# A change to a kernel

A Trainium2 kernel in raw Bass. Each change is traced through the code before it is run; then its result is given, and at the end why.

## The inputs

From the reference program:

~~~python
kernel_name = 'mk_gnn_resnorm_d4_gnn_r8_d339b7'
~~~

The reference program's inputs, by name, type and shape:

~~~text
x: float32 [6250, 128]
src: int32 [106250]
dst: int32 [106250]
edge_type_4: int32 [106250]
edge_weight1: float32 [106250, 1]
node_type_3: int32 [6250]
L0_gnn_W: float32 [128, 128]
L0_gnn_W_self: float32 [128, 128]
L0_gnn_a_in: float32 [4, 64]
L0_gnn_a_out: float32 [4, 64]
L0_gnn_bias: float32 [128]
L0_gnn_ln_gamma: float32 [128]
L0_gnn_ln_beta: float32 [128]
L1_gnn_W_in: float32 [3, 128, 128]
L1_gnn_b_in: float32 [3, 128]
L1_gnn_Wk: float32 [2, 3, 128, 128]
L1_gnn_bk: float32 [2, 3, 128]
L1_gnn_Wq: float32 [2, 3, 128, 128]
L1_gnn_bq: float32 [2, 3, 128]
L1_gnn_Wv: float32 [2, 3, 128, 128]
L1_gnn_bv: float32 [2, 3, 128]
L1_gnn_Wa: float32 [2, 3, 128, 128]
L1_gnn_ba: float32 [2, 3, 128]
L1_gnn_a_rel: float32 [2, 4, 4, 32, 32]
L1_gnn_m_rel: float32 [2, 4, 4, 32, 32]
L1_gnn_mu: float32 [2, 4, 4]
L1_gnn_skip: float32 [2, 3]
L2_gnn_W: float32 [128, 128]
L2_gnn_b: float32 [128]
L3_gnn_edge_w: float32 [1, 128]
L3_gnn_edge_b: float32 [128]
L3_gnn_w1: float32 [128, 128]
L3_gnn_b1: float32 [128]
L3_gnn_w2: float32 [128, 128]
L3_gnn_b2: float32 [128]
L3_gnn_res_w: float32 [128, 128]
L3_gnn_res_b: float32 [128]
L3_gnn_eps: float32 [1]
L3_gnn_gamma: float32 [128]
L3_gnn_beta: float32 [128]
~~~

## The kernel

This version passes the check below. Parts that the changes do not touch are left out, as marked.

~~~python
from contextlib import ExitStack
import concourse.bass as bass
from concourse import mybir
P = 128
N = 6250
E = 106250
D = 128
H = 4
HD = D // H
R = 4
T = 3
NB = -(-N // P)
NP = NB * P
EC = -(-E // (P * 16)) * 16
assert P * EC >= E
CH = 8
GT = 7
assert NB % GT == 0
NCH = EC // CH
IB = 4
HB = 4
FB = 4
LB = 4
CB = 3
assert NCH % IB == 0
CK = 16
NCK = EC // CK
GR = 4
SJ = 16
SN = CK // SJ
QH = 8
# ... lines 32 to 37 stand in the diff
ACT = mybir.ActivationFunctionType
AX = mybir.AxisListType
F32 = mybir.dt.float32
BF16 = mybir.dt.bfloat16
I32 = mybir.dt.int32
U32 = mybir.dt.uint32
ds = bass.ds
class Space:
    def __init__(self, nc, tag):
        self.nc, self.tag, self.ctx, self.sems = nc, tag, ExitStack(), []
    def __enter__(self):
        self.ctx.__enter__()
        return self
    def __exit__(self, *a):
        self.ctx.__exit__(*a)
        if a[0] is None:
            self.nc.clear_and_free_semaphores(self.sems)
            self.nc.all_engine_barrier()
    def sb(self, name, shape, dt=F32):
        return self.ctx.enter_context(self.nc.sbuf_tensor(f"{self.tag}_{name}", shape, dt))
    def ps(self, name, shape, dt=F32):
        return self.ctx.enter_context(self.nc.psum_tensor(f"{self.tag}_{name}", shape, dt))
    def sem(self, name):
        self.sems.append(self.nc.alloc_semaphore(f"{self.tag}_{name}"))
        return self.sems[-1]
    def block(self):
        return self.ctx.enter_context(self.nc.Block())
class Passed:
    def __init__(self, pool, sem):
        self.pool, self.sem = pool, sem
    def __call__(self):
        self.pool.sem_inc(self.sem, 1)
class Chain:
    def __init__(self, eng, sem):
        self.eng, self.sem, self.n = eng, sem, 0
# ... lines 73 to 95 left out
def rows(dram):
    return dram.rearrange("(n p) w -> p n w", p=P)
def rows_of(dram, n, count):
    return dram[n * P:(n + count) * P, :].rearrange("(n p) w -> p n w", p=P)
# ... lines 100 to 107 left out
def load_inputs(nc, g, a):
    with Space(nc, "ld") as s:
# ... lines 110 to 112 left out
        types = s.sb("types", [P, NB], I32)
# ... lines 114 to 118 left out
        cut = s.sb("cut", [P, NB, CH + 1], BF16)
# ... lines 120 to 128 left out
        def split(line, by):
            return line.rearrange("(o b c) -> o b c", o=1, b=by)
        @block.sync
        def _(sp):
# ... lines 133 to 141 left out
            with nc.allow_non_contiguous_dma(reason="one word a node, once"):
                sp.dma_start(types[:, 0:NB - 1], a.node_type[0:(NB - 1) * P].rearrange("(n p) -> p n", p=P)).then_inc(loaded, 16)
                sp.dma_start(types[0:last, NB - 1:NB],
# ... lines 145 to 173 left out
        def _(v):
            link = Chain(v, chain)
            link(v.memset(keys[:, 2, :], 0))
            link(v.memset(types[:, :], 0))
            v.memset(weights[:, :], 0.0)
            link(v.memset(keys[:, 0:2, :], NP - 1))
# ... lines 180 to 202 left out
            for t in range(T):
                v.tensor_scalar(g.TM[:, :, t], types[:, :], float(t), None, ALU.is_equal)
# ... lines 205 to 225 left out
def offsets(v, link, g, k, totals, earlier, summed, tot, end, has):
# ... lines 227 to 229 left out
    link(v.tensor_tensor(tot, end, tot, ALU.subtract))
# ... lines 231 to 236 left out
    link(v.tensor_tensor(tot, g.START[:, k, :], g.dummy[:, :], ALU.subtract))
    link(v.tensor_tensor(tot, tot, has, ALU.mult))
    link(v.tensor_tensor(g.STARTI[:, k, :], tot, g.dummy[:, :], ALU.add))
def count_keys(nc, g, k, tag):
    with Space(nc, tag) as s:
        low, high, counted = s.sem("low"), s.sem("high"), s.sem("counted")
# ... lines 243 to 259 left out
        def _(sp):
            for n, key in enumerate((1, 0)):
# ... lines 262 to 267 left out
        def _(act):
            for n in (0, 1):
                act.wait_ge(across, n + 1)
                act.activation(lows[:, n, 0:even, :].rearrange("p q w -> p (q w)"), px[:, n, 0:even * P], ACT.Copy)
                act.activation(lows[0:EC - even * P, n, even, :], px[0:EC - even * P, n, even * P:(even + 1) * P],
                               ACT.Copy).then_inc(lows_ok, 1)
        @block.vector
        def _(v):
            v.memset(zero[:, :], 0.0).then_inc(zeroed, 1)
            for c in range(NCH):
                if c >= 2:
                    v.wait_ge(counted, c - 1)
                compare(v, olo[:, c % 2, :, :], g.iota_b[:, :], digit_chunk(g, k, c, 0)).then_inc(low, 1)
# ... lines 281 to 286 left out
        def _(pe):
            pe.wait_ge(zeroed, 1)
            pe.matmul(pc[:, 0:NB], zero[:, :], zero[:, 0:NB], start=True, stop=False, skip_group_check=True)
            for c in range(NCH):
                pe.wait_ge(low, c + 1)
# ... lines 292 to 296 left out
                if c in (8, 16):
                    n = c // 8 - 1
                    for q, (start, z) in enumerate(wide):
# ... lines 300 to 323 left out
def table_part(v, link, g, b, k, pb, i):
# ... lines 325 to 353 left out
    elif i == 7:
        link(v.tensor_scalar(small[:, 2:3], small[:, 2:3], -1.0, g.head[:, 0:1], ALU.add, ALU.subtract))
# ... lines 356 to 362 left out
    elif i == 9:
        link(v.tensor_scalar(small[:, 5:6], small[:, 4:5], g.idle[:, 0:1], None, ALU.subtract))
# ... lines 365 to 396 left out
def place_edges(nc, g, k, slots, tag, blank=(), count=None, project=None):
    with Space(nc, tag) as s:
# ... lines 399 to 404 left out
        cleared, zeroed, waited = s.sem("cleared"), s.sem("zeroed"), s.sem("waited")
        olo = s.sb("olo", [P, 2, CH, P], BF16)
        ohi = s.sb("ohi", [P, HB, CH, NB], BF16)
        low = s.sb("low", [P, LB, CH, P], BF16)
# ... lines 409 to 421 left out
            zrow = s.sb("zrow", [P, EC * 4])
        if count is not None:
            more, counted, chain, summed = s.sem("more"), s.sem("counted"), s.sem("chain"), s.sem("summed")
            clo = s.sb("clo", [P, CB, CH, P], BF16)
            chi = s.sb("chi", [P, CB, CH, NB], BF16)
            zero = s.sb("zero", [P, P], BF16)
            tot = s.sb("tot", [P, NB])
            end = s.sb("end", [P, NB])
            has = s.sb("has", [P, NB])
            pc = s.ps("pc", [P, 512])
        if project is not None:
            a, table, done_k, done_slots, starts = project
            b_ = Tables(s)
            x_ok = [s.sem(f"x_ok{b}") for b in (0, 1)]
            x_zero, loaded, gathered, across, typed, masks_out = (s.sem(x) for x in (
                "x_zero", "loaded", "gathered", "across", "typed", "masks_out"))
            x_turned, x_copied, made, scored, evac, packed = (s.sem(x) for x in (
                "x_turned", "x_copied", "made", "scored", "evac", "packed"))
# ... lines 440 to 446 stand in the diff
            xs = s.sb("xs", [P, 2, GT, D])
            xt = s.sb("xt", [P, 2, P])
            ht = s.sb("ht", [P, 2, P])
            row = s.sb("row", [P, 2, W0])
            first = s.sb("first", [P, H])
            p1 = s.ps("p1", [P, 512])
            p2 = s.ps("p2", [P, 512])
        block = s.block()
        TAB0 = 6
        @block.sync
        def _(sp):
            sp.wait_ge(zeroed, 2 if blank else 1)
            sp.dma_start(slots[0:1, :], edge[:, :]).then_inc(cleared, 16)
            n = 1
            for dst, w, whole in blank:
                step = EC * 4 // w
                body = dst[0:P * EC, :].rearrange("(p c) w -> p c w", p=P)
                for c in range(0, EC if whole else 0, step):
                    z = min(step, EC - c)
                    sp.dma_start(body[:, c:c + z, :], zrow[:, 0:z * w].rearrange("p (c w) -> p c w", w=w)).then_inc(cleared, 16)
                    n += 1
                sp.dma_start(dst[P * EC:P * EC + 1, :], zrow[0:1, 0:w]).then_inc(cleared, 16)
                n += 1
                spare = dst[P * EC + 1:dst.shape[0], :].rearrange("(n p) w -> p n w", p=P)
                for c in range(0, spare.shape[1], step):
                    z = min(step, spare.shape[1] - c)
                    sp.dma_start(spare[:, c:c + z, :], zrow[:, 0:z * w].rearrange("p (c w) -> p c w", w=w)).then_inc(cleared, 16)
                    n += 1
            if project is not None:
# ... lines 476 to 478 left out
                        sp.wait_ge(x_turned, (G - 1) * GT)
                    if G < NB // GT - 1:
                        sp.dma_start(xs[:, G % 2, :, :], a.x[G * GT * P:(G + 1) * GT * P, :].rearrange("(n p) w -> p n w", p=P)
                                     ).then_inc(x_ok[G % 2], 16)
                    else:
                        sp.wait_ge(x_zero, 1)
                        sp.dma_start(xs[:, G % 2, 0:GT - 1, :],
                                     a.x[G * GT * P:(NB - 1) * P, :].rearrange("(n p) w -> p n w", p=P)).then_inc(x_ok[G % 2], 16)
                        sp.dma_start(xs[0:N - (NB - 1) * P, G % 2, GT - 1, :], a.x[(NB - 1) * P:N, :]).then_inc(x_ok[G % 2], 16)
                tiles(0)
                sp.dma_start(W[:, 0, :], a.W).then_inc(loaded, 16)
                sp.dma_start(W[:, 1, :], a.W_self).then_inc(loaded, 16)
                sp.wait_ge(gathered, 1)
                with nc.allow_non_contiguous_dma(reason="attention vectors into a block diagonal, once"):
                    for v_, vec in enumerate((a.a_in, a.a_out)):
                        for h in range(H):
                            for half in (0, 1):
                                col = (half * 2 + v_) * H + h
# ... lines 497 to 510 stand in the diff
                sp.wait_ge(stored[0], 16 * (NB - NB // 2))
                sp.wait_ge(stored[1], 16 * (NB // 2))
            sp.wait_ge(cleared, 16 * n)
        @block.vector
        def _(v):
            v.memset(edge[:, :], -1.0).then_inc(zeroed, 1)
            v.tensor_copy(seen[:, 1, :, CH], g.START[:, k, :]).then_inc(seen_ok, 1)
            if count is not None:
                v.memset(zero[:, :], 0.0).then_inc(more, 1)
                link = Chain(v, chain)
            if project is not None:
                link = Chain(v, b_.chain)
                v.memset(A[:, :], 0.0)
                v.tensor_copy(tmc[:, :, :].rearrange("p t n -> p n t"), g.TM[:, :, :]).then_inc(gathered, 1)
            def digits(c):
                if c >= 2:
                    v.wait_ge(tally, c - 1)
# ... lines 528 to 578 left out
            for c in range(-3, NCH + 1):
# ... lines 580 to 596 left out
                if project is not None and 0 <= c - TAB0 < TABLE_PARTS:
                    table_part(v, link, g, b_, done_k, p1[:, 0:3 * P], c - TAB0)
        @block.tensor
        def _(pe):
# ... lines 601 to 634 left out
            def turn_x(n):
# ... lines 636 to 644 left out
                pe.transpose(p1[:, 0:P], xs[:, n // GT % 2, n % GT, :], g.ident[:, :]).then_inc(x_turned, 1)
# ... lines 646 to 660 left out
            if project is not None:
                pe.wait_ge(gathered, 1)
                for t in range(T):
                    o = pe.transpose(p1[0:NB, t * P:(t + 1) * P], tmc[:, t, :], g.ident[:, :])
                o.then_inc(across, 1)
            for c in range(-2, NCH + 1):
# ... lines 667 to 677 left out
                    if c == NCH - 3:
                        pe.wait_ge(chain, 1)
                        pe.matmul(pc[:, NB:2 * NB], g.ones[:, :], g.CNT[:, count, :], start=True, stop=True).then_inc(summed, 1)
                        pe.matmul(pc[:, 2 * NB:3 * NB], g.before[:, :], g.CNT[:, count, :], start=True, stop=True).then_inc(summed, 1)
                if project is not None:
                    if c >= 0 and c % 2 == 0:
                        if 0 <= c // 2 - 1 < NB:
                            score(c // 2 - 1)
                        if c // 2 < NB:
                            turn_x(c // 2)
                    elif c >= 0 and c // 2 < NB:
                        project_x(c // 2)
                    if c == TAB0 + 5:
                        pe.wait_ge(b_.ruled, 1)
                        pe.wait_ge(x_copied, c // 2 + 1)
                        pe.matmul(p1[:, 0:3 * P], g.ones[:, :], b_.diag[:, :, :].rearrange("p a b -> p (a b)"),
                                  start=True, stop=True).then_inc(b_.spread, 1)
        @block.scalar
# ... lines 696 to 702 stand in the diff
                    act.wait_ge(apart, c - LB + 1)
                act.dma_start(low[:, c % LB, :, :].rearrange("p c w -> p (c w)"),
                              g.low_rows[k][c * CH:(c + 1) * CH, :].rearrange("(o c) w -> o (c w)", o=1).to_broadcast([P, CH * P])
                              ).then_inc(row_ok[c % LB], 16)
            def turned_digits(c):
                f = otf[:, c % FB, :, :]
                act.wait_ge(row_ok[c % LB], 16 * (c // LB + 1))
                if c >= FB:
                    act.wait_ge(found, c - FB + 1)
                act.activation(f, low[:, c % LB, :, :], ACT.Square, bias=g.minus[:, 0:1]).then_inc(apart, 1)
                act.wait_ge(apart, c + 1)
                if c >= 2:
                    act.wait_ge(equal, c - 1)
                act.activation(otb[:, c % 2, :, :], f, ACT.Relu, bias=1.0, scale=-1.0).then_inc(low_b, 1)
                act.wait_ge(low_b, c + 1)
                act.activation(f, f, ACT.Relu, bias=1.0, scale=-1.0).then_inc(low_f, 1)
            for c in range(LB - 1):
                load_row(c)
            for c in range(-3, NCH + 1):
# ... lines 722 to 725 left out
                if project is not None and c >= 0 and c // 2 < NB:
                    n = c // 2
                    if c % 2 == 0:
# ... lines 729 to 731 left out
                        act.activation(xt[:, n % 2, :], p1[:, 0:P], ACT.Copy).then_inc(x_copied, 1)
                    else:
                        act.wait_ge(made, n + 1)
                        act.activation(ht[:, n % 2, :], p2[:, 0:P], ACT.Copy).then_inc(evac, 1)
# ... lines 736 to 787 left out
def attention_sweep(nc, g, k, table, width, index, score, voff, array, out, tag):
    dots = score is None
    with Space(nc, tag) as s:
# ... lines 791 to 796 left out
        G = s.sb("G", [P, GR, CK, width])
# ... lines 798 to 818 left out
        W = AW[:, cell:cell + H * CK].rearrange("p (h c) -> p h c", h=H)
        QS = s.ps("QS", [P, QH, D])
        LB = s.ps("LB", [P, 512])
# ... lines 822 to 875 left out
        def _(act):
            act.wait_ge(init, 1)
            def flags(c):
                if c >= 2:
                    act.wait_ge(shifted, c - 1)
                act.activation(FL[:, c % 2, :, 1:CK + 1],
                               g.FNEG[:, k, c * CK:(c + 1) * CK].rearrange("p (o c) -> p o c", o=1).to_broadcast([P, H, CK]),
                               ACT.Copy).then_inc(flagged, 1)
            def turn_values(c):
# ... lines 885 to 887 left out
                act.activation(VT[:, c % 2, :, :], G[:, c % GR, :, voff:voff + D].rearrange("p c w -> p w c"), ACT.Copy).then_inc(turned_v, 1)
# ... lines 889 to 897 left out
            def rows_of(c):
# ... lines 899 to 901 left out
                act.activation(ROW[:, c % 2, :, D + H:RO], M[:, c % 2, :, 1:CK + 1].rearrange("p h c -> p c h"), ACT.Copy)
                act.activation(ROW[:, c % 2, :, 0:D + H], X[:, c % 2, :, :, 1:CK + 1].rearrange("p h d c -> p c (h d)"),
                               ACT.Copy).then_inc(rowed, 1)
# ... lines 905 to 918 left out
        def _(v):
# ... lines 920 to 932 left out
            v.sem_inc(init, 1)
# ... lines 934 to 965 left out
            def shift(c):
# ... lines 967 to 970 left out
                v.tensor_tensor(DW[:, b, :, 1:CK + 1], L[:, :, 1:CK + 1], M[:, b, :, 1:CK + 1], ALU.subtract)
            def fall(c):
                b = c % 2
                v.tensor_tensor(Z[:, b, :, 1:CK + 1], M[:, b, :, 0:CK], M[:, b, :, 1:CK + 1], ALU.subtract).then_inc(z_ok, 1)
# ... lines 975 to 998 left out
            def logits(c):
# ... lines 1000 to 1014 left out
                v.tensor_tensor(DW[:, b, :, 1:CK + 1], lg, M[:, b, :, 1:CK + 1], ALU.subtract)
                link(v.tensor_tensor(Z[:, b, :, 1:CK + 1], M[:, b, :, 0:CK], M[:, b, :, 1:CK + 1], ALU.subtract))
# ... lines 1017 to 1064 left out
            link(v.tensor_tensor(mc[:, 2, :], FR[:, D + H:RO], mc[:, 0, :], ALU.subtract))
            v.tensor_tensor(E[:, :, :], E[:, :, :], cols3(mc[:, 0, :]).to_broadcast([P, H, P]), ALU.subtract).then_inc(shrunk, 1)
# ... lines 1067 to 1085 left out
def plain_sweep(nc, g, a, table, weight, out, tag):
    w = D + 1 if weight else D
    k = 1
    with Space(nc, tag) as s:
# ... lines 1090 to 1094 left out
        G = s.sb("G", [P, GR, CK, D])
# ... lines 1096 to 1143 left out
        def _(act):
            if weight:
                act.wait_ge(chain, 2)
            for c in range(NCK):
                act.wait_ge(summed, c + 1)
                if weight:
                    act.activation(ROW[:, c % 2, :, D], WS[:, c * CK:(c + 1) * CK], ACT.Copy)
                act.activation(ROW[:, c % 2, 0:CK - 1, 0:D], S[:, c % 2, 0:CK - 1, :], ACT.Copy).then_inc(rowed, 1)
        @block.vector
        def _(v):
# ... lines 1154 to 1157 left out
            def beside(c):
# ... lines 1159 to 1166 left out
                if 0 <= G < NB // GT:
                    cut = slice(G * GT, (G + 1) * GT)
                    wide = [P, GT, D]
                    line = vec[:, :].rearrange("p (o d) -> p o d", o=1).to_broadcast(wide)
                    if weight:
                        link(v.tensor_tensor(g.BASE[:, cut, :], cols3(share[:, cut]).to_broadcast(wide), line, ALU.mult))
                        link(v.scalar_tensor_tensor(out=g.BASE[:, cut, :], in0=g.X[:, cut, :], scalar=eps[:, 0:1],
                                                    in1=g.BASE[:, cut, :], op0=ALU.mult, op1=ALU.add))
                    else:
                        own = g.OWN[:, cut, :]
                        link(v.tensor_tensor(own, own, cols3(g.DINV[:, cut]).to_broadcast(wide), ALU.mult))
                        link(v.tensor_tensor(own, own, line, ALU.add))
            for c in range(NCK):
# ... lines 1180 to 1195 left out
                v.sem_inc(used, 1)
# ... lines 1197 to 1207 left out
class Wide:
# ... lines 1209 to 1213 left out
    def run(self, loads, body, stores=()):
# ... lines 1215 to 1233 left out
        def _(act):
            for n, (after, job) in enumerate(self.jobs):
# ... lines 1236 to 1269 left out
        def body(v, link, fn):
            attention_mean(v, link, NV, 1e-8, rec[:, :, :], sq)
            link(v.tensor_tensor(g.HH[:, :, :], g.HH[:, :, :], sq[:, :, :], ALU.add))
        Wide(nc, g, s).run([], body)
def turn_layer(nc, g, a, sums, closes_l0, l, tables, tag):
    gcn = tables is None
    LAG = 11 if gcn else 3
    NG = NB // GT
    RING = 4 if gcn else NG
    with Space(nc, tag) as s:
        fetched = [s.sem(f"fetched{q}") for q in range(NG)]
        masks_ok = [s.sem(f"masks_ok{q}") for q in range(NG)]
        types_ok = [s.sem(f"types_ok{b}") for b in (0, 1)]
        w_ok, par_ok, rel_ok, cleared, scaled, chain, meaned, centered, squared, ready, rooted, ask, ans, normed = (
            s.sem(x) for x in ("w_ok", "par_ok", "rel_ok", "cleared", "scaled", "chain", "meaned", "centered", "squared", "ready",
                               "rooted", "ask", "ans", "normed"))
        turned_x, masked_x, made_h, h_kept, kept = (s.sem(x) for x in ("turned_x", "masked_x", "made_h", "h_kept", "kept"))
        NV = s.sb("NV", [P, RING * GT, RO])
# ... lines 1288 to 1297 stand in the diff
        if closes_l0:
            par = s.sb("par", [P, 3, D])
        else:
            AG = s.sb("AG", [P, 2, GT, D])
            sk = s.sb("sk", [P, T])
            gate = s.sb("gate", [P, 2, NB])
        if gcn:
            W2 = s.sb("W2", [P, D])
            xt = s.sb("xt", [P, 2, P])
            s2 = s.sb("s2", [P, 3, GT])
            SX = s.sb("SX", [P, GT, D])
            pf = s.ps("pf", [P, 512])
            pg = s.ps("pg", [P, 512])
            centered2, squared2, spread2, rooted2, normed2, turned2, copied2, made2, owned = (s.sem(x) for x in (
# ... lines 1312 to 1318 stand in the diff
            kv = s.sb("kv", [P, 2, 2, P])
            qr = s.sb("qr", [P, 4, D])
            row = s.sb("row", [P, 2, R, 2 * D])
            first = s.sb("first", [P, D])
            pT = s.ps("pT", [P, 512])
            pq = s.ps("pq", [P, 512])
            pk = s.ps("pk", [P, 4, 512])
            turned_h, masked_h, made_kvq, kv_kept, q_kept, related, packed_k, packed_v = (s.sem(x) for x in (
                "turned_h", "masked_h", "made_kvq", "kv_kept", "q_kept", "related", "packed_k", "packed_v"))
            put = [s.sem(f"put{r}") for r in range(4)]
            taken, back = s.sem("taken"), s.sem("back")
        stored = [s.sem(f"stored{b}") for b in (0, 1)]
        waited = s.sem("waited")
        block = s.block()
        wide = [P, GT, D]
        def group(G):
            return slice(G * GT, (G + 1) * GT)
        @block.gpsimd
        def _(pool):
# ... lines 1338 to 1345 left out
            if not gcn:
# ... lines 1347 to 1361 left out
                pool.wait_ge(back, 16)
        @block.sync
        def _(sp):
            def masks(G):
                cut = slice(G * GT * P, (G + 1) * GT * P)
                sp.dma_start(MR[:, :, cut], g.masks_b[:, cut].rearrange("(o t) n -> o t n", o=1).to_broadcast([P, T, GT * P])
                             ).then_inc(masks_ok[G], 16)
                if not closes_l0:
                    sp.dma_start(g.HH[:, group(G), :], rows(g.kept_h)[:, group(G), :]).then_inc(masks_ok[G], 16)
                if gcn:
                    sp.dma_start(g.X[:, group(G), :], rows(g.kept_x)[:, group(G), :]).then_inc(masks_ok[G], 16)
                if closes_l0:
                    if G < NG - 1:
                        sp.dma_start(g.X[:, group(G), :], rows_of(a.x, G * GT, GT)).then_inc(masks_ok[G], 16)
                    else:
                        sp.wait_ge(cleared, 1)
                        sp.dma_start(g.X[:, G * GT:NB - 1, :], rows_of(a.x, G * GT, GT - 1)).then_inc(masks_ok[G], 16)
                        sp.dma_start(g.X[0:N - (NB - 1) * P, NB - 1, :], a.x[(NB - 1) * P:N, :]).then_inc(masks_ok[G], 16)
# ... lines 1380 to 1386 stand in the diff
                sp.dma_start(par[:, 2, :], row_of(a.ln_beta)).then_inc(par_ok, 16)
                W, B = a.W_in, a.b_in
            else:
# ... lines 1390 to 1404 stand in the diff
                    for h in range(H):
                        sp.dma_start(bd[h * HD:(h + 1) * HD, m, :, h * HD:(h + 1) * HD],
                                     rel[tables, :, h].rearrange("r d e -> d r e")).then_inc(rel_ok, 16)
            types(1)
            for G in range(1, NG):
                masks(G)
            for s_ in range(-3, NB + LAG):
                if s_ >= 0 and s_ % GT == 0 and 2 <= s_ // GT + 1 < NG:
                    types(s_ // GT + 1)
                G = (s_ + 3) // GT
                if closes_l0 and (s_ + 3) % GT == 0 and G < NG:
                    sp.wait_ge(normed, G + 1)
                    sp.dma_start(rows(g.kept_x)[:, group(G), :], g.X[:, group(G), :]).then_inc(kept, 16)
                G = (s_ - 5) // GT
                if not gcn and (s_ - 5) % GT == 0 and 0 <= G < NG:
                    sp.wait_ge(h_kept, (G + 1) * GT)
                    sp.dma_start(rows(g.kept_h)[:, group(G), :], g.HH[:, group(G), :]).then_inc(kept, 16)
                n = s_ - 2
                if not gcn and 0 <= n < NB:
                    sp.wait_ge(packed_k, n + 1)
                    sp.wait_ge(packed_v, n + 1)
                    sp.dma_start(g.table1[n * P:(n + 1) * P, :, :].rearrange("p r w -> p (r w)"),
                                 row[:, n % 2, :, :].rearrange("p r w -> p (r w)")).then_inc(stored[n % 2], 16)
                n = s_ - 11
                if gcn and 0 <= n < NB and n % GT == GT - 1:
                    sp.wait_ge(owned, n + 1)
                    sp.dma_start(rows(g.table2)[:, group(n // GT), :], g.OWN[:, group(n // GT), :]).then_inc(stored[0], 16)
            if gcn:
                sp.wait_ge(stored[0], 16 * NG)
            else:
                if not closes_l0:
                    sp.wait_ge(kept, 16 * NG)
                else:
                    sp.wait_ge(kept, 16 * 2 * NG)
                sp.wait_ge(stored[0], 16 * (NB - NB // 2))
                sp.wait_ge(stored[1], 16 * (NB // 2))
        @block.vector
        def _(v):
            link = Chain(v, chain)
# ... lines 1444 to 1450 stand in the diff
                v.sem_inc(ask, 1)
                v.wait_ge(ans, 1)
                link(v.tensor_scalar(sk[:, :], sk[:, :], 1.0, None, ALU.add))
                link(v.reciprocal(sk[:, :], sk[:, :]))
                link(v.tensor_scalar(gate[:, 0, :], g.TM[:, :, 0], sk[:, 0:1], None, ALU.mult))
                for t in range(1, T):
                    link(v.scalar_tensor_tensor(out=gate[:, 0, :], in0=g.TM[:, :, t], scalar=sk[:, t:t + 1],
                                                in1=gate[:, 0, :], op0=ALU.mult, op1=ALU.add))
                link(v.tensor_scalar(gate[:, 1, :], gate[:, 0, :], -1.0, 1.0, ALU.mult, ALU.add))
            if gcn:
                link(v.tensor_scalar(g.DINV[:, :], g.CNT[:, 1, :], 1.0, None, ALU.add))
                v.sem_inc(ask, 1)
                v.wait_ge(ans, 2)
                link(v.reciprocal(g.DINV[:, :], g.DINV[:, :]))
            def mean(G, eps, dst):
                v.wait_ge(fetched[G], 16 * GT)
                q = (G % RING) * GT
                cell = NV[:, q:q + GT, 0:D + H].rearrange("p n (h d) -> p n h d", h=H)
# ... lines 1469 to 1511 left out
            def gelu_part(G, j):
# ... lines 1513 to 1531 left out
                elif j == 5:
                    v.wait_ge(masks_ok[G], 48 if gcn else 32)
# ... lines 1534 to 1541 left out
            def mask_x(n):
                v.wait_ge(turned_x, n + 1)
                if n >= 2:
                    v.wait_ge(made_h, n - 1)
                v.tensor_tensor(xm[:, n % 2, :, :], px[:, 0:P].rearrange("p (o n) -> p o n", o=1).to_broadcast([P, T, P]),
                                MR[:, :, n * P:(n + 1) * P], ALU.mult).then_inc(masked_x, 1)
            def keep_h(n):
                v.wait_ge(made_h, n + 1)
                if closes_l0:
                    v.tensor_copy(g.HH[:, n, :], ph[:, 0:D]).then_inc(h_kept, 1)
                else:
                    v.scalar_tensor_tensor(out=g.HH[:, n, :], in0=ph[:, 0:D], scalar=gate[:, 0, n:n + 1], in1=g.HH[:, n, :],
                                           op0=ALU.mult, op1=ALU.add).then_inc(h_kept, 1)
            def mask_h(n):
                v.wait_ge(turned_h, n + 1)
                if n >= 2:
                    v.wait_ge(made_kvq, n - 1)
                v.tensor_tensor(xh[:, n % 2, :, :], pT[:, 0:P].rearrange("p (o n) -> p o n", o=1).to_broadcast([P, T, P]),
# ... lines 1560 to 1568 left out
                if j == 0:
                    v.wait_ge(h_kept, (G + 1) * GT)
                    link(v.tensor_tensor(x, x, g.HH[:, group(G), :], ALU.add))
                    link(v.tensor_reduce(s2[:, 0, :], x, AX.X, ALU.add))
                    link(v.tensor_scalar(s2[:, 0, :], s2[:, 0, :], -1.0 / D, None, ALU.mult))
                    v.tensor_tensor(x, x, cols3(s2[:, 0, :]).to_broadcast(wide), ALU.add).then_inc(centered2, 1)
                elif j == 1:
                    v.wait_ge(squared2, G + 1)
                    link(v.tensor_reduce(s2[:, 1, :], SX[:, :, :], AX.X, ALU.add))
                    v.tensor_scalar(s2[:, 1, :], s2[:, 1, :], 1.0 / D, 1e-5, ALU.mult, ALU.add).then_inc(spread2, 1)
                elif j == 2:
                    v.wait_ge(rooted2, G + 1)
                    link(v.reciprocal(s2[:, 2, :], s2[:, 2, :]))
                    v.tensor_tensor(x, x, cols3(s2[:, 2, :]).to_broadcast(wide), ALU.mult).then_inc(normed2, 1)
                    v.wait_ge(normed2, G + 1)
            def own_rows(n):
                v.wait_ge(made2, n + 1)
                v.tensor_scalar(g.OWN[:, n, :], pg[:, 0:D], g.DINV[:, n:n + 1], None, ALU.mult).then_inc(owned, 1)
            for q in range(GT):
                front(q)
            if not gcn:
                v.wait_ge(rel_ok, 16 * 15)
                link(v.tensor_scalar(mu[:, :], mu[:, :], float(HD) ** -0.5, None, ALU.mult))
                keys = bd[:, 0, :, :].rearrange("p r (h e) -> p (r h) e", h=H)
                v.tensor_tensor(keys, keys, cols3(mu[:, :]).to_broadcast([P, R * H, HD]), ALU.mult).then_inc(scaled, 1)
            for s_ in range(-3, NB + LAG):
                if s_ + 3 < NB:
                    mask_x(s_ + 3)
                if 0 <= s_ + 2 < NB:
                    keep_h(s_ + 2)
                if not gcn:
                    if 0 <= s_ + 1 < NB:
                        mask_h(s_ + 1)
                    if 0 <= s_ - 2 < NB:
                        pack_keys(s_ - 2)
                else:
                    if 0 <= s_ - 10 < NB:
                        own_rows(s_ - 10)
                    if 0 <= s_ - 5 < NB:
                        norm_part((s_ - 5) // GT, (s_ - 5) % GT)
                front(s_ + 3 + GT)
        @block.scalar
        def _(act):
# ... lines 1612 to 1614 left out
            if gcn:
# ... lines 1616 to 1644 left out
            def keep_kvq(n):
                act.wait_ge(made_kvq, n + 1)
                if n >= 2:
                    act.wait_ge(related, n - 1)
                act.activation(kv[:, n % 2, :, :].rearrange("p m n -> p (m n)"), pq[:, 0:2 * P], ACT.Copy).then_inc(kv_kept, 1)
                if n >= 4:
                    act.wait_ge(put[n % 4], 16 * (n // 4))
                act.activation(qr[:, n % 4, :], pq[:, 2 * P:2 * P + D], ACT.Copy).then_inc(q_kept, 1)
            def pack_values(n):
# ... lines 1654 to 1657 left out
                act.activation(row[:, b, :, D:2 * D], pk[:, 2 * b + 1, :].rearrange("p (r w) -> p r w", r=R),
                               ACT.Copy).then_inc(packed_v, 1)
            def copy_x(n):
# ... lines 1661 to 1663 left out
                act.activation(xt[:, n % 2, :], pf[:, 0:P], ACT.Copy).then_inc(copied2, 1)
            def norm_part(G, j):
                if j == 0:
                    act.wait_ge(centered2, G + 1)
                    act.activation(SX[:, :, :], g.X[:, group(G), :], ACT.Square).then_inc(squared2, 1)
                elif j == 1:
                    act.wait_ge(spread2, G + 1)
                    act.activation(s2[:, 2, :], s2[:, 1, :], ACT.Sqrt).then_inc(rooted2, 1)
            for q in range(GT):
                front(q)
            for s_ in range(-3, NB + LAG):
                if not gcn:
                    if 0 <= s_ < NB:
                        keep_kvq(s_)
                    if 0 <= s_ - 2 < NB:
                        pack_values(s_ - 2)
                else:
                    if 0 <= s_ - 8 < NB:
                        copy_x(s_ - 8)
                    if 0 <= s_ - 5 < NB:
                        norm_part((s_ - 5) // GT, (s_ - 5) % GT)
# ... lines 1685 to 1691 stand in the diff
                    pe.wait_ge(normed, G + 1)
                if n >= 1:
                    pe.wait_ge(masked_x, n)
                src = g.X[:, n, :] if closes_l0 else AG[:, G % 2, n % GT, :]
                pe.transpose(px[:, 0:P], src, g.ident[:, :]).then_inc(turned_x, 1)
# ... lines 1697 to 1709 stand in the diff
                    pe.wait_ge(masked_h, n)
                pe.transpose(pT[:, 0:P], g.HH[:, n, :], g.ident[:, :]).then_inc(turned_h, 1)
            def make_kvq(n):
                G, q = n // GT, (n % GT) * P
                types = MT[:, G % 2, q:q + P]
                pe.wait_ge(masked_h, n + 1)
                if n >= 1:
                    pe.wait_ge(kv_kept, n)
                    pe.wait_ge(q_kept, n)
                for m in (0, 1):
# ... lines 1720 to 1730 stand in the diff
                if n >= 2:
                    pe.wait_ge(packed_k, n - 1)
                    pe.wait_ge(packed_v, n - 1)
                pe.matmul(pk[:, 2 * b, :], kv[:, b, 0, :], bd[:, 0, :, :].rearrange("p r d -> p (r d)"), start=True, stop=True)
                pe.matmul(pk[:, 2 * b + 1, :], kv[:, b, 1, :], bd[:, 1, :, :].rearrange("p r d -> p (r d)"),
                          start=True, stop=True).then_inc(related, 1)
            def turn_next(n):
                if n % GT == 0:
                    pe.wait_ge(normed2, n // GT + 1)
                if n >= 1:
                    pe.wait_ge(copied2, n)
                pe.transpose(pf[:, 0:P], g.X[:, n, :], g.ident[:, :]).then_inc(turned2, 1)
            def make_own(n):
                pe.wait_ge(copied2, n + 1)
                if n >= 1:
                    pe.wait_ge(owned, n)
                pe.matmul(pg[:, 0:D], xt[:, n % 2, :], W2[:, :], start=True, stop=True).then_inc(made2, 1)
            for s_ in range(-3, NB + LAG):
                if s_ + 3 < NB:
                    turn_x(s_ + 3)
                if 0 <= s_ + 2 < NB:
                    make_h(s_ + 2)
                if not gcn:
                    if 0 <= s_ + 1 < NB:
                        turn_h(s_ + 1)
                    if s_ == 0:
                        pe.wait_ge(rel_ok, 16 * 15)
                        pe.wait_ge(scaled, 1)
                    if 0 <= s_ < NB:
                        make_kvq(s_)
                    if 0 <= s_ - 1 < NB:
                        relate(s_ - 1)
                else:
                    if s_ == 8:
                        pe.wait_ge(rel_ok, 16)
                    if 0 <= s_ - 8 < NB:
                        turn_next(s_ - 8)
                    if 0 <= s_ - 9 < NB:
                        make_own(s_ - 9)
def turn_plain(nc, g, a, sums, table, NV, tag):
    NG = NB // GT
    with Space(nc, tag) as s:
        fetched = [s.sem(f"fetched{q}") for q in range(NG)]
        chain, centered, squared, spread, rooted, normed, loaded, summed = (s.sem(x) for x in (
            "chain", "centered", "squared", "spread", "rooted", "normed", "loaded", "summed"))
        turned, copied, made, kept, stored = (s.sem(x) for x in ("turned", "copied", "made", "kept", "stored"))
        SQ = s.sb("SQ", [P, 2, GT, D])
        st = s.sb("st", [P, 2, 3, GT])
# ... lines 1779 to 1785 left out
        def group(G):
            return slice(G * GT, (G + 1) * GT)
# ... lines 1788 to 1832 left out
        def _(act):
            def copy(n):
# ... lines 1835 to 1837 left out
                act.activation(xt[:, n % 2, :], pt[:, n % 2, 0:P], ACT.Copy).then_inc(copied, 1)
            def keep(n):
                act.wait_ge(made, n + 1)
                act.activation(g.RES[:, n, :], pb[:, n % 2, 0:D], ACT.Copy).then_inc(kept, 1)
# ... lines 1842 to 1878 left out
def close_all(nc, g, a, sums, NV, out, tag):
    NG = NB // GT
    with Space(nc, tag) as s:
# ... lines 1882 to 1891 left out
        b1 = s.sb("b1", [P, 1])
# ... lines 1893 to 1905 left out
        def group(G):
            return slice(G * GT, (G + 1) * GT)
# ... lines 1908 to 1920 left out
        def _(sp):
            with nc.allow_non_contiguous_dma(reason="one bias word a partition, once"):
                load_rows(sp, loaded, [(ew[:, :], a.edge_w.to_broadcast([P, D])), (w[:, 0, :], a.w1), (w[:, 1, :], a.w2),
                                       (b1[:, :], a.b1.rearrange("(d o) -> d o", o=1)),
# ... lines 1925 to 1934 left out
        def _(v):
# ... lines 1936 to 1964 left out
            for G in range(NG):
                v.tensor_tensor(HH[:, group(G), :], HH[:, group(G), :], flat(stat[:, 0, :]), ALU.subtract).then_inc(parted, 1)
# ... lines 1967 to 1995 left out
        def _(act):
            act.wait_ge(loaded, 96)
            for s_ in range(-3, NB):
                n = s_ + 3
                if n < NB:
# ... lines 2001 to 2003 left out
                    act.activation(xt[:, n % 2, :], pt[:, n % 2, 0:P], ACT.Copy).then_inc(copied, 1)
                n = s_ + 2
                if 0 <= n < NB:
# ... lines 2007 to 2009 left out
                    act.activation(zt[:, n % 2, :], pz[:, n % 2, 0:P], ACT.Relu, bias=b1[:, 0:1]).then_inc(bent, 1)
# ... lines 2011 to 2074 left out
def gnn_kernel(nc, a, out):
    g = Args()
    with ExitStack() as ctx:
        def sb(name, shape, dt=F32):
            return ctx.enter_context(nc.sbuf_tensor(name, shape, dt))
        def dram(name, shape, dt=F32):
            return nc.dram_tensor(name, shape, dt, kind="Internal").ap()
# ... lines 2082 to 2086 left out
        g.TM = sb("TM", [P, NB, T])
# ... lines 2088 to 2090 left out
        g.STARTI = sb("STARTI", [P, 2, NB], U32)
        g.OTHI = sb("OTHI", [P, 2, EC], U32)
        g.KVI = sb("KVI", [P, EC], U32)
        g.WEIGHT = sb("WEIGHT", [P, EC])
        g.KEEP = sb("KEEP", [P, 2, EC])
        g.FNEG = sb("FNEG", [P, 2, EC])
        g.MM = sb("MM", [P, 2, P])
        g.PEN = sb("PEN", [P, 2, P])
        g.SEGI = sb("SEGI", [P, 2, 1], U32)
        g.HEADI = sb("HEADI", [P, 2, 1], U32)
        g.FIRSTI = sb("FIRSTI", [P, 2, 1], U32)
        g.BACKI = sb("BACKI", [P, 2, 1], U32)
        PAD = P * EC + 1 + NP
        slots = [dram(f"slots{k}", (1 + P * EC, RW)) for k in (0, 1)]
        starts = [dram(f"starts{k}", (PAD, H)) for k in (0, 1)]
        queries = g.queries = dram("queries", (PAD, D))
        sums0 = dram("sums0", (P * EC + 1 + P, RO))
        sums2 = dram("sums2", (P * EC + 1 + P, D))
# ... lines 2109 to 2115 stand in the diff
        table2 = g.table2 = dram("table2", (NP, D))
        table3 = dram("table3", (NP, D))
        with nc.sbuf_tensor("HH0", [P, NB, D], F32) as g.HH:
            with nc.sbuf_tensor("NS", [P, NB, 2 * H], F32) as g.NS:
                with ExitStack() as sort:
                    def sbs(name, shape, dt=F32):
                        return sort.enter_context(nc.sbuf_tensor(name, shape, dt))
                    g.before = sbs("before", [P, P])
                    g.after = sbs("after", [P, P])
                    g.zeros = sbs("zeros", [P, P])
                    g.dummy = sbs("spare", [P, NB])
                    g.slot = sbs("slot", [P, EC])
                    g.col = sbs("col", [P, EC])
                    g.head = sbs("head", [P, 1])
                    g.idle = sbs("idle", [P, 1])
                    g.START = sbs("START", [P, 2, NB])
                    with ExitStack() as inputs:
                        def sbi(name, shape, dt=F32):
                            return inputs.enter_context(nc.sbuf_tensor(name, shape, dt))
                        g.minus = sbi("minus", [P, 1])
                        g.low_rows = [dram(f"low_rows{k}", (EC, P), BF16) for k in (0, 1)]
# ... lines 2137 to 2175 left out
_NAMES = {
# ... lines 2177 to 2179 left out
    "L0_gnn_bias": "bias", "L0_gnn_ln_gamma": "ln_gamma", "L0_gnn_ln_beta": "ln_beta",
    "L1_gnn_W_in": "W_in", "L1_gnn_b_in": "b_in", "L1_gnn_Wk": "Wk", "L1_gnn_bk": "bk", "L1_gnn_Wq": "Wq",
    "L1_gnn_bq": "bq", "L1_gnn_Wv": "Wv", "L1_gnn_bv": "bv", "L1_gnn_Wa": "Wa", "L1_gnn_ba": "ba",
    "L1_gnn_a_rel": "a_rel", "L1_gnn_m_rel": "m_rel", "L1_gnn_mu": "mu", "L1_gnn_skip": "skip",
    "L2_gnn_W": "W2", "L2_gnn_b": "b2g",
    "L3_gnn_edge_w": "edge_w", "L3_gnn_edge_b": "edge_b", "L3_gnn_w1": "w1", "L3_gnn_b1": "b1", "L3_gnn_w2": "w2",
# ... lines 2186 to 2203 left out
~~~

## The check

Each version is built for the chip and then run in the instruction-level simulator with its race detector on. The run must end, and the outputs must be finite and agree with the reference within bounds. A version can fail by a data race, a semaphore race, a deadlock, NaN or inf, wrong values, a read of memory that it has not written, or a refusal by the build. The simulator fills memory that was never written with NaN and refuses most reads of bytes that still belong to an earlier tile.

## Change 1, to the kernel above

~~~diff
--- before.py
+++ after.py
@@ -32,6 +32,7 @@
 QB = 3
 BIG = 1.0e30
 RW = 4
+PART = 32
 W0 = D + 2 * H
 RO = H * (HD + 1) + H
 ALU = mybir.AluOpType
@@ -440,7 +441,6 @@
             stored = [s.sem(f"stored{b}") for b in (0, 1)]
             put, taken, back = s.sem("put"), s.sem("taken"), s.sem("back")
             tmc = s.sb("tmc", [P, T, NB])
-            tf = s.sb("tf", [NB, T, P])
             tb = s.sb("tb", [NB, T, P], BF16)
             W = s.sb("W", [P, 2, D])
             A = s.sb("A", [P, 4 * H])
@@ -497,14 +497,13 @@
                                 sp.dma_start(A[h * HD:(h + 1) * HD, col:col + 1],
                                              vec[h:h + 1, half * HD:(half + 1) * HD].rearrange("o d -> d o")).then_inc(loaded, 16)
                 sp.wait_ge(typed, 1)
-                sp.dma_start(g.masks_f.rearrange("t (n p) -> n t p", p=P), tf[:, :, :]).then_inc(masks_out, 16)
                 sp.dma_start(g.masks_b.rearrange("t (n p) -> n t p", p=P), tb[:, :, :]).then_inc(masks_out, 16)
                 for n_ in range(NB):
                     if n_ % GT == 0 and n_ + GT < NB:
                         tiles(n_ // GT + 1)
                     sp.wait_ge(packed, n_ + 1)
                     sp.dma_start(table[n_ * P:(n_ + 1) * P, :], row[:, n_ % 2, :]).then_inc(stored[n_ % 2], 16)
-                sp.wait_ge(masks_out, 32)
+                sp.wait_ge(masks_out, 16)
                 sp.wait_ge(b_.loaded, 32)
                 sp.wait_ge(x_ok[0], 16 * (NB // GT // 2 + 2))
                 sp.wait_ge(x_ok[1], 16 * (NB // GT // 2))
@@ -696,7 +695,6 @@
         def _(act):
             if project is not None:
                 act.wait_ge(across, 1)
-                act.activation(tf[:, :, :].rearrange("p t n -> p (t n)"), p1[0:NB, 0:T * P], ACT.Copy)
                 act.activation(tb[:, :, :].rearrange("p t n -> p (t n)"), p1[0:NB, 0:T * P], ACT.Copy).then_inc(typed, 1)
             def load_row(c):
                 if c >= LB:
@@ -1288,10 +1286,13 @@
         rec = s.sb("rec", [P, GT, H])
         SQ = s.sb("SQ", [P, 2, GT, D])
         MR = s.sb("MR", [P, T, NP], BF16)
-        MT = s.sb("MT", [T, 2, GT * P])
+        MT = s.sb("MT", [PART * 3, 2, GT * P], BF16)
         st = s.sb("st", [P, 3, GT])
         w1 = s.sb("w1", [P, T, D])
-        b1 = s.sb("b1", [T, D])
+        lines = 1 if gcn else 4
+        bias = s.sb("bias", [PART * 3, lines, D])
+        bp = s.sb("bp", [PART * 3, lines, D], BF16)
+        bias_ok, bias_set = s.sem("bias_ok"), s.sem("bias_set")
         xm = s.sb("xm", [P, 2, T, P])
         px = s.ps("px", [P, 512])
         ph = s.ps("ph", [P, 512])
@@ -1312,7 +1313,6 @@
                 "centered2", "squared2", "spread2", "rooted2", "normed2", "turned2", "copied2", "made2", "owned"))
         else:
             w3 = s.sb("w3", [P, 3, T, D])
-            b3 = s.sb("b3", [T, 3, D])
             bd = s.sb("bd", [P, 2, R, D])
             mu = s.sb("mu", [P, R * H])
             xh = s.sb("xh", [P, 2, T, P])
@@ -1380,7 +1380,9 @@
             def types(G):
                 if G >= 2:
                     sp.wait_ge(made_h if gcn else made_kvq, (G - 1) * GT)
-                sp.dma_start(MT[:, G % 2, :], g.masks_f[:, G * GT * P:(G + 1) * GT * P]).then_inc(types_ok[G % 2], 16)
+                for i in range(3):
+                    sp.dma_start(MT[i * PART:i * PART + T, G % 2, :], g.masks_b[:, G * GT * P:(G + 1) * GT * P]
+                                 ).then_inc(types_ok[G % 2], 16)
             if closes_l0:
                 sp.dma_start(par[:, 0, :], row_of(a.bias)).then_inc(par_ok, 16)
                 sp.dma_start(par[:, 1, :], row_of(a.ln_gamma)).then_inc(par_ok, 16)
@@ -1390,15 +1392,17 @@
                 sp.dma_start(sk[:, :], a.skip[l].rearrange("(o t) -> o t", o=1).to_broadcast([P, T])).then_inc(par_ok, 16)
                 W, B = a.Wa[l], a.ba[l]
             sp.dma_start(w1[:, :, :], W.rearrange("t i o -> i t o")).then_inc(w_ok, 16)
-            sp.dma_start(b1[:, :], B).then_inc(w_ok, 16)
+            sp.wait_ge(cleared, 1)
+            for i in range(3):
+                for m, line in enumerate((B,) if gcn else (B, a.bk[tables], a.bv[tables], a.bq[tables])):
+                    sp.dma_start(bias[i * PART:i * PART + T, m, :], line).then_inc(bias_ok, 16)
             masks(0)
             types(0)
             if gcn:
                 sp.dma_start(W2[:, :], a.W2).then_inc(rel_ok, 16)
             else:
-                for m, (Wm, Bm) in enumerate(((a.Wk, a.bk), (a.Wv, a.bv), (a.Wq, a.bq))):
+                for m, Wm in enumerate((a.Wk, a.Wv, a.Wq)):
                     sp.dma_start(w3[:, m, :, :], Wm[tables].rearrange("t i o -> i t o")).then_inc(rel_ok, 16)
-                    sp.dma_start(b3[:, m, :], Bm[tables]).then_inc(rel_ok, 16)
                 sp.dma_start(mu[:, :], a.mu[tables].rearrange("(o r) h -> o (r h)", o=1).to_broadcast([P, R * H])).then_inc(rel_ok, 16)
                 sp.wait_ge(cleared, 1)
                 for m, rel in enumerate((a.a_rel, a.m_rel)):
@@ -1444,7 +1448,17 @@
             if not gcn:
                 if closes_l0:
                     v.memset(g.X[:, NB - 1, :], 0.0)
-                v.memset(bd[:, :, :, :], 0.0).then_inc(cleared, 1)
+                v.memset(bd[:, :, :, :], 0.0)
+            v.memset(MT[:, :, :], 0.0)
+            v.memset(bias[:, :, :], 0.0).then_inc(cleared, 1)
+            v.wait_ge(bias_ok, 48 * lines)
+            link(v.tensor_copy(bp[:, :, :], bias[:, :, :]))
+            for part in (1, 2):
+                for q in range(part, 3):
+                    low = slice(q * PART, (q + 1) * PART)
+                    link(v.tensor_tensor(bias[low, :, :], bias[low, :, :], bp[low, :, :], ALU.subtract))
+                    link(v.tensor_copy(bp[low, :, :], bias[low, :, :]))
+            v.sem_inc(bias_set, 1)
             v.wait_ge(par_ok, 48 if closes_l0 else 16)
             if not closes_l0:
                 link(v.tensor_scalar(sk[:, :], sk[:, :], -1.0, None, ALU.mult))
@@ -1685,7 +1699,8 @@
                 front(s_ + 3 + GT)
         @block.tensor
         def _(pe):
-            pe.wait_ge(w_ok, 32)
+            pe.wait_ge(w_ok, 16)
+            pe.wait_ge(bias_set, 1)
             def turn_x(n):
                 G = n // GT
                 if n % GT == 0:
@@ -1697,13 +1712,13 @@
             def make_h(n):
                 G, q = n // GT, (n % GT) * P
                 if n % GT == 0:
-                    pe.wait_ge(types_ok[G % 2], 16 * (G // 2 + 1))
+                    pe.wait_ge(types_ok[G % 2], 48 * (G // 2 + 1))
                 pe.wait_ge(masked_x, n + 1)
                 if n >= 1:
                     pe.wait_ge(h_kept, n)
                 for t in range(T):
                     pe.matmul(ph[:, 0:D], xm[:, n % 2, t, :], w1[:, t, :], start=(t == 0), stop=False)
-                pe.matmul(ph[:, 0:D], MT[:, G % 2, q:q + P], b1[:, :], start=False, stop=True).then_inc(made_h, 1)
+                pe.matmul(ph[:, 0:D], MT[:, G % 2, q:q + P], bp[:, 0, :], start=False, stop=True).then_inc(made_h, 1)
             def turn_h(n):
                 pe.wait_ge(h_kept, n + 1)
                 if n >= 1:
@@ -1720,11 +1735,11 @@
                     o = pq[:, m * P:(m + 1) * P]
                     for t in range(T):
                         pe.matmul(o, w3[:, m, t, :], xh[:, n % 2, t, :], start=(t == 0), stop=False)
-                    pe.matmul(o, b3[:, m, :], types, start=False, stop=True)
+                    pe.matmul(o, bp[:, 1 + m, :], types, start=False, stop=True)
                 o = pq[:, 2 * P:2 * P + D]
                 for t in range(T):
                     pe.matmul(o, xh[:, n % 2, t, :], w3[:, 2, t, :], start=(t == 0), stop=False)
-                pe.matmul(o, types, b3[:, 2, :], start=False, stop=True).then_inc(made_kvq, 1)
+                pe.matmul(o, types, bp[:, 3, :], start=False, stop=True).then_inc(made_kvq, 1)
             def relate(n):
                 b = n % 2
                 pe.wait_ge(kv_kept, n + 1)
@@ -2109,7 +2124,6 @@
         sums3 = dram("sums3", (P * EC + 1 + P, D + 1))
         g.kept_x = dram("kept_x", (NP, D))
         g.kept_h = dram("kept_h", (NP, D))
-        g.masks_f = dram("masks_f", (T, NP))
         g.masks_b = dram("masks_b", (T, NP), BF16)
         table0 = dram("table0", (NP, W0))
         table1 = g.table1 = dram("table1", (NP, R, 2 * D))
~~~

### Trace

1. The hunks in order.
 - Constants: `PART = 32` is added.
 - `place_edges` buffers: `tf` is dropped and `tb` (BF16) stays.
 - `place_edges` sync: the store to `g.masks_f` is dropped, and the `masks_out` wait goes from 32 to 16.
 - `place_edges` scalar: the ACTIVATE from `p1` into `tf` is dropped. The one into `tb` keeps its increment of `typed`.
 - `turn_layer` buffers: `MT` becomes [96, 2, 896] BF16. `b1` becomes `bias` (F32) and `bp` (BF16), each [96, lines, 128]. New semaphores are `bias_ok` and `bias_set`. `b3` goes.
 - `types(G)`: three DMAs from `g.masks_b` replace one from `g.masks_f`.
 - `turn_layer` sync: `b1` leaves `w_ok`, a `cleared` wait is added, 3·lines bias DMAs go on `bias_ok`, and the three `b3` loads leave `rel_ok`.
 - Vector: memsets of `MT` and `bias`, then the split into `bp`, then `bias_set`.
 - Tensor: `w_ok` wait 16, `bias_set` wait 1, `types_ok` wait 48 per use, and the bias matmuls use `bp`.
 - `gnn_kernel`: the DRAM tensor `masks_f` goes.

2. `place_edges` counts. Only one DMA now increments `masks_out`, by 16, and the wait is `sp.wait_ge(masks_out, 16)`. `typed` is still incremented once, by the ACTIVATE into `tb`. The removed ACTIVATE carried no increment. The mask store reads `tb` after `sp.wait_ge(typed, 1)`. This closes.

3. Is `masks_b` a valid source for `MT`? It is (T, NP) BF16 in DRAM, and `MT` is now BF16, so no cast is asked of a DMA issued from SP. The slice is [3, 896] on both sides. The masks are copies of `is_equal` results, 0 or 1, exact in bf16. Its writer is the store of `tb`, waited for at the end of the sync block. This closes.

4. `MT` initialisation. Vector runs `v.memset(MT[:, :, :], 0.0)` and then `v.memset(bias[:, :, :], 0.0).then_inc(cleared, 1)`. The Trainium skill says that VectorE's queue is strict FIFO, and the increment sits on the last of these memsets. SP runs `sp.wait_ge(cleared, 1)` before the bias DMAs, and `types(0)` follows in the same queue. Rows 3 to 31, 35 to 63 and 67 to 95 keep zero in `MT`. The same rows of `bias` are zero, so of `bp` too. No NaN enters a 96-row matmul.

5. Is `cleared` incremented in the gcn call? The two new memsets stand outside `if not gcn:`, so yes, once. Every printed wait on it is for 1. Vector reaches the memsets without waiting on SP in the printed lines. This closes.

6. `bias_ok`. Non-gcn: i = 0, 1, 2 with m = 0..3 gives 12 DMAs, or 192. The wait is 48 · 4 = 192. Gcn: 3 DMAs give 48, and the wait is 48 · 1 = 48. These agree.

7. The split. `bp` is first the bf16 rounding of all rows. Part 1 visits q = 1 and 2: it subtracts `bp`, then rounds the residue. Part 2 visits q = 2 once more. Rows at 0 hold the leading part, rows at 32 the first residue and rows at 64 the second, so their sum restores the bias closely. All operands of each instruction start at one partition, 0, 32 or 64. Each step passes through `link`, whose body is left out but which is the kernel's chaining device. `bias_set` comes after.

8. Bias indices. The loaded order is B, bk, bv, bq at 0, 1, 2, 3. PE uses `bp[:, 0, :]` in `make_h`, `bp[:, 1 + m, :]` with m = 0 for keys and 1 for values, and `bp[:, 3, :]` for queries. The shapes are 96×128 against 96×128, output 128×128 in PSUM, both operands BF16. The earlier matmuls of the group are F32 pairs, each its own instruction, and PSUM accumulates fp32. The order is right.

9. `types_ok`. NB = 49, so NG = 7. Group 0 and group 1 each add 48 to their own semaphore. Group 2 is issued at s_ = 7 after `made_h` (gcn) or `made_kvq` (otherwise) reaches 7, by when PE has passed the wait of 48 for group 0. It brings semaphore 0 to 96, and the wait for G = 2 is 48 · 2 = 96. G = 6 waits for 192, with groups 0, 2, 4 and 6 giving 192. This closes.

10. `w_ok` now receives one DMA (`w1`), 16, and PE waits for 16. This closes.

11. `rel_ok`, non-gcn. Did the waits follow the removal of three loads? Before: 3 matrices and 3 biases (6), `mu` (1), and `bd` with m in 2 and h in 4 (8), making 15 DMAs and 240. After the diff the loop `for m, Wm in enumerate((a.Wk, a.Wv, a.Wq)):` issues only 3. Then `mu` adds 1 and `bd` adds 8. The total is 12, or 192.

12. The waits in the kernel are `v.wait_ge(rel_ok, 16 * 15)` in the vector block after the `front(q)` loop, and `pe.wait_ge(rel_ok, 16 * 15)` at s_ == 0. Neither line is in any hunk, so both still ask for 240. The old sum of 15 accounts for the full 240, so no unseen line of the passing kernel was needed to supply increments. No hunk adds one: the bias loads go to `bias_ok`. 192 never reaches 240.

13. Consequence in the first non-gcn `turn_layer` call. Vector stops before its main loop, so `mask_x(0)` never runs and `masked_x` stays 0. PE issues `turn_x(0)`, then stalls before its second transpose on `pe.wait_ge(masked_x, n)` with n = 1. `h_kept` and `scaled` never come, and SP stalls later on counters that these engines feed. Nothing already in flight can raise `rel_ok` further.

14. The gcn call: `W2` gives 16 and PE waits `rel_ok` for 16, which agrees. That call is not the problem.

15. Space: per partition `MT` falls from 7168 to 3584 bytes. `bias` and `bp` take 2048 + 1024 against 512 + 1536 removed. The net is a fall, so no build refusal comes from space.

16. Weighing. The mask path, the zeroed padding, the three-way split and the new bias counts all close. The one fault is certain on every schedule: two waits for 240 on a semaphore that ends at 192. It comes before Vector's main loop, so the forecast is a hang in the first non-gcn `turn_layer`.

Verdict before the run: it deadlocks (chance of passing: 2 in 100).

### Result

The version deadlocked.

~~~text
DeadlockException: Deadlock detected!
simulate(): machine quiescent with 17 timeline(s) still parked — deadlock:
  core 0 I-34560: parked on SemWait { wait: SyncWait { sync_type: semaphore, id: 141, ant_name: Some("t0_q_kept"), wait_mode: sem_ge_imm, wait_value: Some(1), wait_reg: None }, receive_overhead_ns: 8 }
  core 0 I-34875: parked on SemWait { wait: SyncWait { sync_type: semaphore, id: 143, ant_name: Some("t0_packed_k"), wait_mode: sem_ge_imm, wait_value: Some(1), wait_reg: None }, receive_overhead_ns: 0 }
  core 0 I-35140: parked on SemWait { wait: SyncWait { sync_type: semaphore, id: 118, ant_name: Some("t0_rel_ok"), wait_mode: sem_ge_imm, wait_value: Some(240), wait_reg: None }, receive_overhead_ns: 7 }
  core 0 I-35963: parked on SemWait { wait: SyncWait { sync_type: semaphore, id: 123, ant_name: Some("t0_centered"), wait_mode: sem_ge_imm, wait_value: Some(3), wait_reg: None }, receive_overhead_ns: 8 }
[cut]
~~~

## Trying a fix

Steps 11 and 12 found this fault. The message's `t0_rel_ok` wait, value 240, is the `16 * 15` asked for in the vector and tensor blocks, against 12 loads giving 192. The waits for `t0_q_kept`, `t0_packed_k` and `t0_centered` plausibly follow from it. Both counts must become 12.

~~~diff
--- before.py
+++ after.py
@@ -1602,5 +1602,5 @@
                 front(q)
             if not gcn:
-                v.wait_ge(rel_ok, 16 * 15)
+                v.wait_ge(rel_ok, 16 * 12)
                 link(v.tensor_scalar(mu[:, :], mu[:, :], float(HD) ** -0.5, None, ALU.mult))
                 keys = bd[:, 0, :, :].rearrange("p r (h e) -> p (r h) e", h=H)
@@ -1770,5 +1770,5 @@
                         turn_h(s_ + 1)
                     if s_ == 0:
-                        pe.wait_ge(rel_ok, 16 * 15)
+                        pe.wait_ge(rel_ok, 16 * 12)
                         pe.wait_ge(scaled, 1)
                     if 0 <= s_ < NB:
~~~

Three weight matrices, `mu` and eight `bd` blocks give 12 loads, or 192, which both waits now ask for, so all of them are still waited for in full. The gcn wait of 16 stands. What remains is what the hang hid: a race on `MT`, `bias` or `bp`, the chain over partition slices, or a matmul group that mixes F32 and BF16 pairs. The `types_ok` and `bias_ok` counts agree with their DMAs, so a pass is likelier than not. Chance of passing: 77 in 100.

The patched version passed the check.

The run confirms that 12 · 16 = 192 closes both waits, and that no second fault lay behind the hang for this check; the patched version was not run on a chip. It cures the fault and gives up no overlap and no part of the change. The `t0_rel_ok` wait in the message is the vector block's alone: by step 13 PE stalls earlier, on `masked_x`, and would have met its own wait for 240 only once the vector block's was mended. Both waits were mended in one run, so the need for the tensor block's edit rests on the code, not on a run. The gcn wait for 16 matches its one load and needs no mending.

## Why change 1 failed

The rule comes from the code: a wait for at least a count passes only if the increments left on its semaphore add up to at least that count. Before the change the three `b3` loads supplied the missing 48. The repair keeps the waits whole, because 192 is reached only when all twelve loads have landed; the Trainium skill states that only a DMA's full 16 means its data has arrived. A chip would hang too, since no instruction supplies the 48 (not run).

The trace in hindsight. The forecast was right, and steps 11 and 12 decided it. The pass of the patched version, with only the two constants changed, settles for the simulator the open points of the bias split, the 96-row matmuls and the `types_ok` counts. Step 7 rested on the left-out body of `link`. Step 4 took strict FIFO on VectorE as completion order for the `MT` memset, which carries no increment of its own; the `bd` memset, which lost its increment in the change, now rests on the same order. The simulator pass does not settle that for a chip.

To carry over. When a change removes DMAs or moves them to another semaphore, recount the increments left on the old one and compare them with every wait on it, on each engine and each branch, including waits that no hunk shows.
